# A change to a kernel

A Trainium2 kernel in Tile for eight cores. Each change is traced through the code before it is run; then its result is given, and at the end why.

## The inputs

From the reference program:

~~~python
kernel_name = 'mk_flamingo_gated_d2_seqx_r8_06e8e5'
~~~

The reference program's inputs, by name, type and shape, before any split over the cores:

~~~text
x: bfloat16 [32, 128, 128]
ctx_1024: bfloat16 [32, 128, 128]
g_xattn: bfloat16 [2]
g_ffn: bfloat16 [2]
L0_xattn_Wq: bfloat16 [128, 128]
L0_xattn_bq: bfloat16 [128]
L0_xattn_Wk: bfloat16 [128, 128]
L0_xattn_bk: bfloat16 [128]
L0_xattn_Wv: bfloat16 [128, 128]
L0_xattn_bv: bfloat16 [128]
L0_xattn_Wo: bfloat16 [128, 128]
L0_xattn_bo: bfloat16 [128]
L0_ffn_Wg: bfloat16 [128, 8]
L0_ffn_W1: bfloat16 [8, 128, 256]
L0_ffn_W2: bfloat16 [8, 256, 128]
L1_xattn_Wq: bfloat16 [128, 128]
L1_xattn_Wkv: bfloat16 [128, 256]
L1_ffn_gate_w: bfloat16 [8, 128]
L1_ffn_w1: bfloat16 [8, 128, 512]
L1_ffn_b1: bfloat16 [8, 512]
L1_ffn_w2: bfloat16 [8, 512, 128]
L1_ffn_b2: bfloat16 [8, 128]
~~~

## The kernel

This version passes the check below. Parts that the changes do not touch are left out, as marked.

~~~python
import numpy as np
import ml_dtypes
import concourse.bass as bass
import concourse.tile as tile
from concourse import mybir
from concourse.kernels.custom_comms.mesh import (
    tile_mesh_allgather_device,
    tile_mesh_alltoall_device,
)
BF = mybir.dt.bfloat16
F16 = mybir.dt.float16
F32 = mybir.dt.float32
I32 = mybir.dt.int32
U32 = mybir.dt.uint32
ACT = mybir.ActivationFunctionType
ALU = mybir.AluOpType
AX = mybir.AxisListType
NB = 4
P = 128
H = 16
E = 8
CAP = 512
KEY_SHIFT = 10
STEPS = (61200, 3600, 212, 13, 1, 0)
NS = len(STEPS) - 1
SAFE = 60.0
EXP_SET = "natural_log_exp_and_others"
USE_IF = True
IF_ENGINES = (mybir.EngineType.PE, mybir.EngineType.DVE, mybir.EngineType.Activation)
Y0_DVE = (6, 7)
DG_POOL = (3, 6)
SPLIT = 2
TOK_GROUPS = ((0, 2), (2, 4))
GROUPS = [list(range(8))]
def input_shard_spec():
    return {"x": (("core_a", "core_b", "hbm"), None, None),
            "ctx_1024": (("core_a", "core_b", "hbm"), None, None)}
def _consts():
    p = np.arange(P)
# ... lines 40 to 58 left out
    def pack(d, dt):
        off, cols, o = {}, [], 0
        for k, v in d.items():
            v = np.asarray(v, np.float64)
            off[k] = (o, o + v.shape[1])
            o += v.shape[1]
            cols.append(v)
        return np.ascontiguousarray(np.concatenate(cols, 1).astype(dt)), off
    return pack(a, ml_dtypes.bfloat16), pack(b, ml_dtypes.bfloat16), pack(f, np.float32)
def kernel(tc, ins, outs):
# ... lines 69 to 75 left out
    with st:
# ... lines 77 to 79 left out
        ps_s = st.enter_context(tc.psum_pool(name="ps_s", bufs=2))
        ps_a = st.enter_context(tc.psum_pool(name="ps_a", bufs=4))
        def T(shape, dt, name):
            return cp.tile(shape, dt, name=name)
        def W(shape, dt, name, bufs=2):
            return wk.tile(shape, dt, name=name, bufs=bufs)
        def PS(shape, dt, name):
            return ps_a.tile(shape, dt, name=name, tag="a")
        def BS(b):
            return slice(b * P, (b + 1) * P)
        ct = [T(s, F32 if i == 2 else BF, f"ct{i}") for i, (_, s, _) in enumerate(consts)]
        def C(i, k):
            o = consts[i][2][k]
            return ct[i][:, o[0]:o[1]]
# ... lines 94 to 102 left out
        wq1p = T([P, 2, 2, 64], BF, "wq1p")
# ... lines 104 to 137 left out
        gw_sb = T([E, P], BF, "gw_sb")
        nc.sync.dma_start(out=gw_sb[:], in_=ins["L1_ffn_gate_w"][:, :])
        b2_sb = T([E, P], BF, "b2_sb")
        nc.sync.dma_start(out=b2_sb[:], in_=ins["L1_ffn_b2"][:, :])
        w1_1 = T([P, E, 512], BF, "w1_1")
        nc.sync.dma_start(out=w1_1[:], in_=ins["L1_ffn_w1"][:, :, :].rearrange("e d f -> d e f"))
        w1_r = T([P, E, 512], BF, "w1_r")
        nc.sync.dma_start(out=w1_r[:], in_=ins["L1_ffn_w1"][:, P - 1:P, :].rearrange("e d f -> d e f").broadcast_to([P, E, 512]))
        w2_1 = T([P, E, 4, P], BF, "w2_1")
        nc.sync.dma_start(out=w2_1[:], in_=ins["L1_ffn_w2"][:, :, :].rearrange("e (p c) d -> p e c d", c=4))
        ident = C(0, "ident")
        ident32 = C(2, "ident32")
        ones_r = T([1, P], BF, "ones_r")
        nc.vector.memset(ones_r[:], 1.0)
        eps = T([P, 1], F32, "eps")
        nc.vector.memset(eps[:], 1e-5)
        eidx = T([P, NB, E], U32, "eidx")
        for e in range(E):
            nc.gpsimd.memset(eidx[:, :, e:e + 1], E - 1 - e)
        ident8 = T([P, P, E], BF, "ident8")
        nc.gpsimd.tensor_copy(ident8[:], ident.unsqueeze(2).to_broadcast([P, P, E]))
        mex = T([P, 2, P], BF, "mex")
        nc.gpsimd.memset(mex[:], 0.0)
        nc.gpsimd.tensor_tensor(w1_1[:], w1_1[:], w1_r[:], ALU.subtract)
        nc.sync.dma_start(out=w1_1[P - 1:P].rearrange("o e f -> o (e f)"), in_=ins["L1_ffn_b1"][:, :].rearrange("(o e) f -> o (e f)", o=1))
        xn_d = T([P, NB, P], BF, "xn_d")
        nc.gpsimd.memset(xn_d[:, :, P - 1:P], 1.0)
        class LN:
            def __init__(self, xs, name, raw=None):
                self.xs, self.raw, self.name = xs, raw, name
                self.mv = T([P, NB, 2], F32, "mv" + name)
                self.rstd = T([P, NB, 1], F32, "rstd" + name)
                self.xt = T([P, NB, P], BF, "xt" + name)
                self.xns, self.pl, self.st, self.nm, self.nb, self.ex = {}, {}, {}, {}, {}, {}
                if raw is not None:
                    self.pr = T([P, NB, E], F32, "pr" + name)
            def stats_only(self, b):
                stt = W([P, 6], F32, "stt", bufs=4)
                nc.vector.bn_stats(stt[:], self.xs[:, b, :])
                nc.vector.bn_aggr(self.mv[:, b, :], stt[:])
            def bn(self, b):
                self.st[b] = W([P, 6], F32, "stt", bufs=4)
                nc.vector.bn_stats(self.st[b][:], self.xs[:, b, :])
            def aggr(self, b):
                nc.vector.bn_aggr(self.mv[:, b, :], self.st[b][:])
            def stats(self, bs):
                for b in bs:
                    self.bn(b)
                for b in bs:
                    self.aggr(b)
            def rstds(self, r):
                nc.scalar.activation(self.rstd[:, r], self.mv[:, r, 1:2], ACT.Ln, bias=eps[:, 0:1])
                nc.scalar.activation(self.rstd[:, r], self.rstd[:, r], ACT.Exp, scale=-0.5)
            def negmax(self, r, pl):
                self.pl[r.start] = pl
                nm = W([P, r.stop - r.start, 1], F32, "nm")
                self.nm[r.start] = nm
                nc.vector.tensor_reduce(nm[:], pl, axis=AX.X, op=ALU.max, negate=True)
            def nbias(self, r):
                nb = W([P, r.stop - r.start, 1], F32, "nb")
                self.nb[r.start] = nb
                nc.vector.tensor_tensor(nb[:], self.nm[r.start][:], self.rstd[:, r], ALU.mult)
            def softmax_a(self, r):
                ex = W([P, r.stop - r.start, E], F32, "ex")
                self.ex[r.start] = ex
                for b in range(r.start, r.stop):
                    i = b - r.start
                    nc.scalar.activation(ex[:, i], self.pl[r.start][:, i], ACT.Exp, bias=self.nb[r.start][:, i], scale=self.rstd[:, b])
            def softmax_b(self, r):
                n = r.stop - r.start
                ex = self.ex[r.start]
                rs = W([P, n, 1], F32, "rs")
                nc.vector.tensor_reduce(rs[:], ex[:], axis=AX.X, op=ALU.add)
                yield
                nc.vector.reciprocal(rs[:], rs[:])
                yield
                nc.vector.tensor_tensor(self.pr[:, r], ex[:], rs[:].to_broadcast([P, n, E]), ALU.mult)
            def xn(self, b):
                self.xns[b] = W([P, P], BF, "xn", bufs=4)
                nc.vector.tensor_scalar(self.xns[b][:], self.xs[:, b, :], self.mv[:, b, 0:1], self.rstd[:, b, :], ALU.subtract, ALU.mult)
            def xn_t(self, b, pt):
                nc.tensor.transpose(pt, self.xns[b][:], ident)
        def kproj(wkp, bias, hf, kb):
            pk = PS([P, 512], F32, "pk")
            nc.tensor.matmul(pk[:], lhsT=wkp[:, hf].rearrange("p s r -> p (s r)"), rhs=ctxT[:], start=True, stop=True)
            nc.scalar.activation(kb[:, hf, :], pk[:], ACT.Identity, bias=bias)
        def kmask(kt, hf, kb):
            for j in range(4):
                nc.vector.tensor_scalar(kt[:, hf, j, :], kb[:, hf, :], C(2, "mask")[:, j:j + 1], None, ALU.mult)
        def vproj(wv, v):
            pv = PS([P, NB, P], F32, "pv")
            for b in range(NB):
                nc.tensor.matmul(pv[:, b, :], lhsT=ctxT[:, BS(b)], rhs=wv, start=True, stop=True)
            return lambda: nc.vector.tensor_copy(v[:].rearrange("p b h e -> p (b h) e")[:, :, 0:8], pv[:].rearrange("p b (h e) -> p (b h) e", e=8))
        vs = [T([P, NB, H, 9], BF, f"v{i}") for i in range(2)]
        for v in vs:
            nc.gpsimd.memset(v[:, :, :, 8:9], 1.0)
        def sqmax_a(src, name, pn, now=True):
            sq = W([P, 2, 512], BF, "sq")
            for hf in range(2):
                nc.gpsimd.tensor_tensor(sq[:, hf], src[:, hf], src[:, hf], ALU.mult)
            for hf in range(2):
                for b in range(NB):
                    nc.tensor.matmul(pn[:, hf * NB + b, :], lhsT=sq[:, hf, BS(b)], rhs=C(1, "hsel"), start=True, stop=True)
            mm = T([P, 1], F32, "sqm" + name)
            def rest():
                nc.vector.tensor_reduce(mm[:], pn.rearrange("p a h -> p (a h)"), axis=AX.X, op=ALU.max)
                return mm
            return rest() if now else rest
        def sqmax_b(mm, name, pm, now=True):
            nc.tensor.transpose(pm, mm[:], ident32)
            mx = T([1, 1], F32, "sqx" + name)
            def rest():
                nc.vector.tensor_reduce(mx[:], pm, axis=AX.X, op=ALU.max)
                return mx
            return rest() if now else rest
        class Attn:
            def __init__(self, ln, wqp, bq, kt, v, scale, name):
                self.ln, self.wqp, self.bq, self.kt, self.v, self.scale = ln, wqp, bq, kt, v, scale
                self.qt = T([P, 2, 512], BF, "qt" + name)
                self.flag = T([1, 1], I32, "flag" + name)
                self.name = name
                self.sT, self.pT, self.bankA, self.o = {}, {}, {}, {}
            def q(self, b, pq):
                for hf in range(2):
                    nc.tensor.matmul(pq[:, hf, :], lhsT=self.wqp[:, hf].rearrange("p s r -> p (s r)"), rhs=self.ln.xt[:, b, :], start=True, stop=True)
                nc.scalar.activation(self.qt[:, :, BS(b)], pq, ACT.Copy)
            def q_all(self, hf):
                pq = PS([P, 512], F32, "pqa")
                nc.tensor.matmul(pq[:], lhsT=self.wqp[:, hf].rearrange("p s r -> p (s r)"), rhs=self.ln.xt[:].rearrange("p b t -> p (b t)"), start=True, stop=True)
                nc.scalar.activation(self.qt[:, hf, :], pq[:], ACT.Identity, bias=self.bq[:, hf:hf + 1])
            def check(self, qmx, kmx):
                ok = W([1, 1], F32, "ok")
                nc.vector.tensor_tensor(ok[:], qmx[:], kmx[:], ALU.mult)
                nc.vector.tensor_scalar(self.flag[:], ok[:], (SAFE / self.scale) ** 2, None, ALU.is_gt)
            def redo(self, b):
                qt, kt = self.qt, self.kt
                if True:
                    for hf in range(2):
                        for s in range(2):
                            rs = slice(64 * s, 64 * s + 32)
                            sm = PS([P, 4, P], F32, "sm")
                            nc.tensor.matmul(sm[:], lhsT=qt[rs, hf, BS(b)], rhs=kt[rs, hf, :, BS(b)], start=True, stop=True)
                            nc.vector.tensor_reduce(mex[:, hf, 64 * s + 32:64 * s + 36], sm[:], axis=AX.X, op=ALU.max, negate=True)
                    pm = PS([P, 2, P], BF, "pm")
                    for hf in range(2):
                        nc.tensor.transpose(pm[:, hf, :], mex[:, hf, :], ident)
                    for s in range(2):
                        nc.vector.tensor_copy(qt[64 * s + 32:64 * s + 36, :, BS(b)], pm[64 * s + 32:64 * s + 36, :, :])
                for u in (2 * b, 2 * b + 1):
                    self.S(u)
                    self.exp(u)
                    self.av(u)
            def S(self, u):
                b, hf = u // 2, u % 2
                sT = ps_s.tile([P, 2, 4, P], F32, name="sT", tag="s")
                self.sT[u] = sT
                for j in range(4):
                    for s in range(2):
                        rs = slice(64 * s, 64 * s + 64)
                        nc.tensor.matmul(sT[:, s, j, :], lhsT=self.kt[rs, hf, j, BS(b)], rhs=self.qt[rs, hf, BS(b)], start=True, stop=True)
            def exp(self, u):
                pT = W([P, 8, P], BF, "pT", bufs=3)
                self.pT[u] = pT
                nc.scalar.activation(pT[:], self.sT[u][:].rearrange("p s j q -> p (s j) q"), ACT.Exp, scale=self.scale)
            def av(self, u):
                b, hf = u // 2, u % 2
                if u % 4 == 0:
                    self.bankA[b // 2] = PS([P, 512], F32, "bankA")
                po = self.bankA[b // 2][:, 0:288].rearrange("p (b h e) -> p b h e", b=2, h=H)
                for h in range(8):
                    nc.tensor.matmul(po[:, b % 2, hf * 8 + h, :], lhsT=self.pT[u][:, h, :], rhs=self.v[:, b, hf * 8 + h, :], start=True, stop=True)
            def norm(self, g):
                po = self.bankA[g][:, 0:288].rearrange("p (h e) -> p h e", e=9)
                rc = W([P, 2 * H, 1], F32, "rc")
                nc.vector.reciprocal(rc[:], po[:, :, 8:9])
                o = W([P, 2 * H, 8], BF if self.name == "0" else F32, "o" + self.name)
                nc.vector.tensor_tensor(o[:], po[:, :, 0:8], rc[:].to_broadcast([P, 2 * H, 8]), ALU.mult)
                self.o[g] = o[:].rearrange("p (b h) e -> p b (h e)", b=2)
        def tiebroken(pr, name):
            k = T([P, NB, E], F32, "tb" + name)
            nc.vector.tensor_scalar(k[:].bitcast(U32), pr[:].bitcast(U32), 0xFFFFFFF8, None, ALU.bitwise_and)
            nc.vector.tensor_tensor(k[:].bitcast(U32), k[:].bitcast(U32), eidx[:], ALU.bitwise_or)
            return k
        lnA = LN(x_sb, "a")
        lnA.stats(range(NB))
        lnA.rstds(slice(0, NB))
        pc = PS([P, NB, P], BF, "ptc")
        for b in range(NB):
            nc.tensor.transpose(pc[:, b, :], ctx_sb[:, b, :], ident)
# ... lines 328 to 360 left out
        tg = T([P, 4], F32, "tg")
        x1 = T([P, NB, P], F32, "x1")
        lnB = LN(x1, "b", raw=True)
# ... lines 364 to 370 left out
        fs = {}
        def hilo(src, hi, lo, name, p=P, scale=1.0):
            f = T([p, E], F32, name)
            nc.vector.tensor_scalar(f[:], src, scale, None, ALU.mult)
            yield
            nc.vector.tensor_copy(hi, f[:])
            yield
            nc.vector.tensor_tensor(lo, f[:], hi, ALU.subtract)
        def both(*gens):
            gens = list(gens)
            while gens:
                gens = [g for g in gens if next(g, gens) is None]
# ... lines 383 to 413 left out
        oTs, bankB = {}, {}
        R = lambda g: slice(2 * g, 2 * g + 2)
        pb3 = lambda ap: ap.rearrange("p (b d) -> p b d", b=2)
        def c_ot(g):
            pot = pb3(at0.bankA[g][:, 288:416].bitcast(BF))
            for i in range(2):
                nc.tensor.transpose(pot[:, i], at0.o[g][:, i], ident)
            oTs[g] = W([P, 2, P], BF, "oT")
            nc.vector.tensor_copy(oTs[g][:], pot)
        def c_px(g):
            bankB[g] = PS([P, 512], F32, "bankB")
            px = bankB[g][:, 0:272].rearrange("p (b d) -> p b d", b=2)
            for i in range(2):
                nc.tensor.matmul(px[:, i], lhsT=ones_r[:], rhs=bo2[:, 0:136], start=True, stop=False)
                nc.tensor.matmul(px[:, i, 128:136], lhsT=ones_r[:], rhs=bo2[:, 136:144], start=False, stop=False)
                for k in range(2):
                    nc.tensor.matmul(px[:, i, 128:136], lhsT=xrT[:, 2 * g + i], rhs=wc[:, k], start=False, stop=False)
                nc.tensor.matmul(px[:, i, 128:136], lhsT=oTs[g][:, i], rhs=wom[:, 136:144], start=False, stop=False)
                nc.tensor.matmul(px[:, i], lhsT=oTs[g][:, i], rhs=wom[:, 0:136], start=False, stop=True)
        pxv = lambda g: bankB[g][:, 0:272].rearrange("p (b d) -> p b d", b=2)
        def c_x1(g):
            nc.vector.scalar_tensor_tensor(x1[:, R(g)], pxv(g)[:, :, 0:128], tg[:, 0:1], x_sb[:, R(g)], ALU.mult, ALU.add)
        def c_nm(g):
            lnB.negmax(R(g), pxv(g)[:, :, 128:136])
        def c_key(g):
            nc.vector.tensor_scalar(key_i[:, R(g)], pr0[:, R(g)].bitcast(U32), KEY_SHIFT, None, ALU.logical_shift_right)
            nc.vector.tensor_copy(k16[:, R(g)].rearrange("p b e w -> p (b e) w"), key_i[:, R(g)].rearrange("p b e -> p (b e)").unsqueeze(2).to_broadcast([P, 2 * E, 16]))
        def c_kt(g):
            for i in range(2):
                nc.tensor.transpose(at0.bankA[g][:, i * P:(i + 1) * P], k16[:, 2 * g + i].rearrange("p e w -> p (e w)"), ident32)
        def c_krep(g):
            nc.scalar.activation(krep[:, R(g)], pb3(at0.bankA[g][:, 0:256]), ACT.Copy)
        def c_xn(g):
            pt = pb3(bankB[g][:, 272:400].bitcast(BF))
            for i in range(2):
                lnB.xn(2 * g + i)
            for i in range(2):
                lnB.xn_t(2 * g + i, pt[:, i])
            nc.vector.tensor_copy(lnB.xt[:, R(g)], pt)
            nc.vector.tensor_copy(key[:, R(g)], key_i[:, R(g)])
        def check(at, kb, pa, pb_, kmx=None):
            q_m = sqmax_a(at.qt[:], "q" + at.name, pa[0])
            k_m = None if kb is None else sqmax_a(kb[:], "k" + at.name, pa[1])
            yield
            q_x = sqmax_b(q_m, "q" + at.name, pb_[0])
            if kb is not None:
                kmx = sqmax_b(k_m, "k" + at.name, pb_[1])
            yield
            at.check(q_x, kmx)
# ... lines 463 to 483 left out
        kt1 = T([P, 2, 4, 512], BF, "kt1")
        kb1 = T([P, 2, 512], BF, "kb1")
        pk1 = ps_s.tile([P, 2, 512], F32, name="pk1", tag="s")
        for hf in range(2):
# ... lines 488 to 499 left out
        pv1 = ps_s.tile([P, 2, 512], F32, name="pv1", tag="s")
# ... lines 501 to 503 left out
        c8 = lambda ap: ap.rearrange("p (a h) -> p a h", h=8)
# ... lines 505 to 527 left out
        for _ in lnB.softmax_b(R(1)):
# ... lines 529 to 535 left out
        def fallback0(g):
# ... lines 537 to 541 left out
            c_x1(g)
            lnB.stats(range(2 * g, 2 * g + 2))
            c_nm(g)
            lnB.rstds(R(g))
            lnB.nbias(R(g))
            lnB.softmax_a(R(g))
            for _ in lnB.softmax_b(R(g)):
                pass
            c_key(g)
            c_kt(g)
            c_krep(g)
            c_xn(g)
        if USE_IF:
            f0 = nc.values_load(at0.flag[:], engines=IF_ENGINES, min_val=0, max_val=1)
            for g in range(2):
# ... lines 557 to 560 left out
        y0 = T([P, E, NB, P], BF, "y0")
        xtB = lnB.xt[:].rearrange("p b t -> p (b t)")
        hT0, py0 = {}, {}
        def ffn0_up(e):
            pu = ps_s.tile([P, 2, 512], F32, name="pu", tag="s")
            for c in range(2):
                nc.tensor.matmul(pu[:, c, :], lhsT=w1_0[:, e, :].rearrange("p (f c) -> p c f", c=2)[:, c, :], rhs=xtB, start=True, stop=True)
            hT0[e] = W([P, 2, 512], BF, "hT0", bufs=3)
            nc.scalar.activation(hT0[e][:], pu[:], ACT.Gelu)
        def ffn0_down(e, evac=True):
            py0[e] = PS([P, NB, P], F32, "py")
            for b in range(NB):
                for c in range(2):
                    nc.tensor.matmul(py0[e][:, b, :], lhsT=hT0[e][:, c, BS(b)], rhs=w2_0[:, e, c, :], start=c == 0, stop=c == 1)
            if evac or e not in Y0_DVE:
                ffn0_evac(e, True)
        def ffn0_evac(e, early=False):
            if e in Y0_DVE:
                early or nc.vector.tensor_copy(y0[:, e], py0[e][:])
            elif early:
                nc.scalar.activation(y0[:, e], py0[e][:], ACT.Copy)
        tb0 = tiebroken(pr0, "0")
        prg = T([P, NB, E], F32, "prg")
        nc.vector.tensor_scalar(prg[:], pr0[:], tg[:, 2:3], None, ALU.mult)
        kmask(kt1, 0, kb1)
        kmask(kt1, 1, kb1)
        thr = C(2, "thr0")
        junk = T([P, 512], BF, "junk")
        jk = T([P, 17], F32, "jk")
        mask16 = C(1, "mask16")
        pre = C(2, "pre0")
        ffn0_up(0)
        ffn0_up(1)
        for i in range(NS):
            cnt = T([P, 1], F16, f"cnt{i}")
            nc.vector.tensor_scalar(junk[:], kall[:], thr, 0.0, ALU.is_ge, ALU.add, accum_out=cnt[:])
            pct = PS([P, 16], F32, "pct")
            nc.tensor.matmul(pct[:], lhsT=cnt[:].to_broadcast([P, P]), rhs=mask16, start=True, stop=True)
            d = T([P, 1], F32, f"d{i}")
            nc.vector.tensor_scalar(jk[:, 0:16], pct[:], CAP - 0.5, 0.0, ALU.is_ge, ALU.add, accum_out=d[:])
            nthr = T([P, 1], F32, f"thr{i + 1}")
            nc.vector.scalar_tensor_tensor(nthr[:], d[:], float(STEPS[i]), pre, ALU.mult, ALU.add)
            if i + 1 < NS:
                npre = T([P, 1], F32, f"pre{i + 1}")
                nc.vector.tensor_tensor(npre[:], nthr[:], C(2, "dw")[:, i + 1:i + 2], ALU.add)
                pre = npre[:]
            thr = nthr[:]
            ffn0_down(i)
            if i + 2 < E:
                ffn0_up(i + 2)
        tall = T([P, 8, 1], F32, "tall")
        tile_mesh_allgather_device(tc, tall[:], thr, "R p f -> S p R f", replica_groups=GROUPS)
        gsum = T([E, 1], F32, "gsum")
        nc.vector.tensor_reduce(gsum[:], gw_sb[:], axis=AX.X, op=ALU.add)
        nc.vector.tensor_scalar(gsum[:], gsum[:], 1.0 / P, None, ALU.mult)
        gwc = T([E, P], F32, "gwc")
        nc.vector.tensor_scalar(gwc[:], gw_sb[:], gsum[:], None, ALU.subtract)
        pg = PS([P, E], F32, "pg")
        nc.tensor.transpose(pg[:], gwc[:], ident32[0:E, 0:E])
        lnD_raw = T([P, E], F32, "gwT")
        nc.vector.tensor_copy(lnD_raw[:], pg[:])
        for e in range(NS, E):
            ffn0_down(e, evac=False)
            if e + 2 < E:
                ffn0_up(e + 2)
        nc.scalar.preload_act_table_set(EXP_SET)
        pn1 = PS([P, 64], F32, "pn1")
        km1 = sqmax_a(kb1[:], "k1", pn1[:].rearrange("p (a h) -> p a h", h=8))
        pm1 = PS([1, P], F32, "pm1")
        kmx1 = sqmax_b(km1, "k1", pm1[:])
        sel = T([P, NB, E], F32, "sel")
        nc.vector.tensor_tensor(sel[:], key[:], tall[:].rearrange("p e o -> p o e").to_broadcast([P, NB, E]), ALU.is_ge)
        val = T([P, NB, E], F32, "val")
        nc.vector.scalar_tensor_tensor(val[:], sel[:], 2.0 ** -60, tb0[:], ALU.add, ALU.mult)
        best = T([P, NB, 1], F32, "best")
        nc.vector.tensor_reduce(best[:], val[:], axis=AX.X, op=ALU.max)
        for e in range(NS, E):
            ffn0_evac(e)
        gate = T([P, NB, E], BF, "gate0")
        def gate_b(b):
            nc.vector.scalar_tensor_tensor(gate[:, b], val[:, b], best[:, b], prg[:, b], ALU.is_equal, ALU.mult)
        x2 = T([P, NB, P], F32, "x2")
        lnC = LN(x2, "c")
        x3 = T([P, NB, P], F32, "x3")
        at1 = Attn(lnC, wq1p, None, kt1, vs[1], 128 ** -0.5, "1")
        pbank, pqs, dgs = {}, {}, {}
        pzs = {}
        def p0_dve(b):
            gate_b(b)
            dgs[b] = W([P, P, E], BF, "dg8")
            nc.vector.tensor_tensor(dgs[b][:], ident8[:], gate[:, b:b + 1, :].to_broadcast([P, P, E]), ALU.mult)
        def p0_pe(b, i=0):
            if i == 0:
                pbank[b] = PS([P, 512], F32, "pbank")
            else:
                pbank[b] = pbank[b - 1]
            pzs[b] = pbank[b][:, i * P:(i + 1) * P]
            for e in range(E):
                nc.tensor.matmul(pzs[b], lhsT=dgs[b][:, :, e], rhs=y0[:, e, b, :], start=e == 0, stop=e == E - 1)
        def p1(b0, b1):
            nc.vector.tensor_tensor(x2[:, b0:b1], pbank[b0][:, 0:(b1 - b0) * P].rearrange("p (b d) -> p b d", b=b1 - b0), x1[:, b0:b1], ALU.add)
            lnC.stats(range(b0, b1))
        def p_t(b0, b1):
            n = b1 - b0
            pt = pbank[b0][:, 256:256 + 64 * n].bitcast(BF).rearrange("p (b d) -> p b d", b=n)
            for b in range(b0, b1):
                lnC.xn(b)
                lnC.xn_t(b, pt[:, b - b0])
            nc.vector.tensor_copy(lnC.xt[:, b0:b1], pt)
        def p_q(b0, b1):
            n = b1 - b0
            pq = PS([P, 2, n * P], F32, "pq")
            for hf in range(2):
                nc.tensor.matmul(pq[:, hf], lhsT=wq1p[:, hf].rearrange("p s r -> p (s r)"), rhs=lnC.xt[:, b0:b1].rearrange("p b t -> p (b t)"), start=True, stop=True)
            nc.scalar.activation(at1.qt[:, :, b0 * P:b1 * P], pq[:], ACT.Copy)
        lnD = LN(x3, "d", raw=True)
        pr1 = lnD.pr
        xrs = {}
        def d_x3(g):
            at1.norm(g)
            nc.vector.scalar_tensor_tensor(x3[:, R(g)], at1.o[g], tg[:, 1:2], x2[:, R(g)], ALU.mult, ALU.add)
            bankB[g] = PS([P, 512], F32, "bankB")
            for i in range(2):
                nc.tensor.transpose(bankB[g][:, i * P:(i + 1) * P], x3[:, 2 * g + i, :], ident32)
            lnD.stats(range(2 * g, 2 * g + 2))
        def d_raw(g):
            xrs[g] = W([P, 2, P], F32, "xr")
            nc.scalar.activation(xrs[g][:], pb3(bankB[g][:, 0:256]), ACT.Copy)
        def d_lg(g):
            lg = bankB[g][:, 256:272].rearrange("p (b e) -> p b e", b=2)
            for i in range(2):
                nc.tensor.matmul(lg[:, i], lhsT=xrs[g][:, i], rhs=lnD_raw[:], start=True, stop=True)
            lnD.negmax(R(g), lg)
        def d_xn(g):
            pt = pb3(bankB[g][:, 272:400].bitcast(BF))
            for i in range(2):
                b = 2 * g + i
                nc.vector.tensor_scalar(xn_d[:, b, 0:P - 1], x3[:, b, 0:P - 1], lnD.mv[:, b, 0:1], lnD.rstd[:, b, :], ALU.subtract, ALU.mult)
                nc.tensor.transpose(pt[:, i], xn_d[:, b, :], ident)
            nc.vector.tensor_copy(lnD.xt[:, R(g)], pt)
        p0_dve(0)
        p0_pe(0)
        p0_dve(1)
        p0_pe(1)
        p1(0, 1)
        lnC.rstds(slice(0, 1))
        p0_dve(2)
        p0_pe(2)
        p_t(0, 1)
        p_q(0, 1)
        p1(1, 2)
        lnC.rstds(slice(1, 2))
        at1.S(0)
        p0_dve(3)
        p0_pe(3, 1)
        at1.S(1)
        at1.exp(0)
        p_t(1, 2)
        p_q(1, 2)
        p1(2, 4)
        at1.exp(1)
        at1.S(2)
        at1.av(0)
        lnC.rstds(slice(2, 4))
        at1.exp(2)
        at1.S(3)
        at1.av(1)
        p_t(2, 4)
        at1.exp(3)
        p_q(2, 4)
        at1.av(2)
        at1.S(4)
        at1.exp(4)
        at1.av(3)
        at1.S(5)
        at1.exp(5)
        d_x3(0)
        at1.av(4)
        at1.S(6)
        at1.exp(6)
        at1.av(5)
        ck = check(at1, None, (c8(bankB[0][:, 400:464]),), (bankB[0][0:1, 272:400],), kmx1)
        at1.S(7)
        d_raw(0)
        lnD.rstds(R(0))
        at1.exp(7)
        at1.av(6)
        d_lg(0)
        lnD.nbias(R(0))
        lnD.softmax_a(R(0))
        at1.av(7)
        next(ck)
        d_x3(1)
        for _ in lnD.softmax_b(R(0)):
            pass
        next(ck)
        d_raw(1)
        lnD.rstds(R(1))
        next(ck, None)
        d_xn(0)
        d_lg(1)
        lnD.nbias(R(1))
        lnD.softmax_a(R(1))
        d_xn(1)
        for _ in lnD.softmax_b(R(1)):
            pass
        def fallback1(g):
            for b in (2 * g, 2 * g + 1):
                at1.redo(b)
            d_x3(g)
            d_raw(g)
            lnD.rstds(R(g))
            d_lg(g)
            lnD.nbias(R(g))
            lnD.softmax_a(R(g))
            for _ in lnD.softmax_b(R(g)):
                pass
            d_xn(g)
        if USE_IF:
            f1 = nc.values_load(at1.flag[:], engines=IF_ENGINES, min_val=0, max_val=1)
            for g in range(2):
                with tc.If(f1 == 1, preferred_fallthrough_block=False):
                    fallback1(g)
        xtD = lnD.xt[:].rearrange("p b t -> p (b t)")
        def gate_weights():
            tb1 = tiebroken(pr1, "1")
            m1 = T([P, NB, 1], F32, "t1")
            nc.vector.tensor_reduce(m1[:], tb1[:], axis=AX.X, op=ALU.max)
            k2 = T([P, NB, E], F32, "k2")
            nc.vector.tensor_tensor(k2[:], tb1[:], m1[:].to_broadcast([P, NB, E]), ALU.is_lt)
            nc.vector.tensor_tensor(k2[:], k2[:], tb1[:], ALU.mult)
            m2 = T([P, NB, 1], F32, "t2")
            nc.vector.tensor_reduce(m2[:], k2[:], axis=AX.X, op=ALU.max)
            g1 = T([P, NB, E], F32, "g1")
            nc.vector.tensor_tensor(g1[:], tb1[:], m2[:].to_broadcast([P, NB, E]), ALU.is_ge)
            nc.vector.tensor_tensor(g1[:], g1[:], pr1[:], ALU.mult)
            sm = T([P, NB, 1], F32, "t3")
            nc.vector.tensor_reduce(sm[:], g1[:], axis=AX.X, op=ALU.add)
            nc.vector.tensor_scalar(sm[:], sm[:], 1e-9, None, ALU.add)
            nc.vector.reciprocal(sm[:], sm[:])
            nc.vector.tensor_scalar(sm[:], sm[:], tg[:, 3:4], None, ALU.mult)
            nc.vector.tensor_tensor(g1[:], g1[:], sm[:].to_broadcast([P, NB, E]), ALU.mult)
            nc.vector.tensor_copy(g1b[:], g1[:])
            return g1
        g1b = T([P, NB, E], BF, "g1b")
        def bias2():
            pgt = PS([E, NB, P], BF, "pgt")
            for b in range(NB):
                nc.tensor.transpose(pgt[:, b, :], g1b[:, b, :], ident)
            g1T = T([E, NB, P], BF, "g1T")
            nc.vector.tensor_copy(g1T[:], pgt[:])
            pb2 = PS([P, NB, P], F32, "pb2")
            for b in range(NB):
                nc.tensor.matmul(pb2[:, b, :], lhsT=g1T[:, b, :], rhs=b2_sb[:], start=True, stop=True)
            nc.vector.tensor_tensor(x4[:], pb2[:], x3[:], ALU.add)
        x4 = T([P, NB, P], F32, "x4")
        hT1, up_done = {}, {}
        mine = T([P, NB, P], BF, "mine")
        def up1(seg, cc):
            e, b0, b1 = seg
            n = (b1 - b0) * P
            if cc == 0:
                hT1[seg] = W([P, 4, 512], BF, "hT1", bufs=3)
            pu = ps_s.tile([P, 2, 512], F32, name="pu1", tag="s")
            for c2 in range(2):
                c = 2 * cc + c2
                nc.tensor.matmul(pu[:, c2, 0:n], lhsT=w1_1[:, e, :].rearrange("p (f c) -> p c f", c=4)[:, c, :], rhs=xtD[:, b0 * P:b1 * P], start=True, stop=True)
            nc.scalar.activation(hT1[seg][:, 2 * cc:2 * cc + 2, 0:n], pu[:, :, 0:n], ACT.Gelu)
        def down1(seg):
            e, b0, b1 = seg
            py = PS([P, b1 - b0, P], F32, "py1")
            for b in range(b0, b1):
                for c in range(4):
                    nc.tensor.matmul(py[:, b - b0, :], lhsT=hT1[seg][:, c, BS(b - b0)], rhs=w2_1[:, e, c, :], start=c == 0, stop=c == 3)
            for b in range(b0, b1):
                seen[b] += 1
                nc.vector.scalar_tensor_tensor(mine[:, b, :] if seen[b] == E else x4[:, b, :], py[:, b - b0, :], g1[:, b, e:e + 1],
                                               x4[:, b, :], ALU.mult, ALU.add)
            if seen[b0] == E:
                send(b0, b1)
        def send(b0, b1):
            n = (b1 - b0) * P
            every = T([P, 8, n], BF, f"every{b0}")
            tile_mesh_allgather_device(tc, every[:], mine[:, b0:b1].rearrange("p b d -> p (b d)"), "R p f -> S p R f", replica_groups=GROUPS)
            oview = out[:, :, :].rearrange("(r b) p d -> p b r d", r=8)
            eview = every[:].rearrange("p r (b d) -> p b r d", b=b1 - b0)
            for b in range(b0, b1):
                nc.sync.dma_start(out=oview[:, b], in_=eview[:, b - b0])
        seen = [0] * NB
        segs = [(e, 0, NB) for e in range(E - SPLIT)]
        segs += [(e, b0, b1) for b0, b1 in TOK_GROUPS for e in range(E - SPLIT, E)]
        items = [(seg, cc) for seg in segs for cc in range(2)]
        up1(*items[0])
        up1(*items[1])
        g1 = gate_weights()
        late = None
        for i, (seg, cc) in enumerate(items):
            if i and i + 1 < len(items):
                up1(*items[i + 1])
            if i == 1:
                bias2()
            if cc == 0 and late:
                down1(late)
            late = seg if cc else None
        down1(late)
~~~

## The check

Each version is built for the chip and then run in the instruction-level simulator with its race detector on. The run must end, and the outputs must be finite and agree with the reference within bounds. A version can fail by a data race, a semaphore race, a deadlock, NaN or inf, wrong values, a read of memory that it has not written, or a refusal by the build. The simulator fills memory that was never written with NaN and refuses most reads of bytes that still belong to an earlier tile. Tile gives a tile its slot at its first write; tiles of one tag take their slots in the order in which the code first writes them, while other ready work may be reordered; a deadlock over slots is found when the kernel is built.

## Change 1, to the kernel above

~~~diff
--- before.py
+++ after.py
@@ -27,7 +27,7 @@
 EXP_SET = "natural_log_exp_and_others"
 USE_IF = True
 IF_ENGINES = (mybir.EngineType.PE, mybir.EngineType.DVE, mybir.EngineType.Activation)
-Y0_DVE = (6, 7)
+Y0_DVE = (4, 5)
 DG_POOL = (3, 6)
 SPLIT = 2
 TOK_GROUPS = ((0, 2), (2, 4))
@@ -149,6 +149,8 @@
         ident32 = C(2, "ident32")
         ones_r = T([1, P], BF, "ones_r")
         nc.vector.memset(ones_r[:], 1.0)
+        mhalf = T([P, NB, 1], F32, "mhalf")
+        nc.gpsimd.memset(mhalf[:], -0.5)
         eps = T([P, 1], F32, "eps")
         nc.vector.memset(eps[:], 1e-5)
         eidx = T([P, NB, E], U32, "eidx")
@@ -185,7 +187,11 @@
                     self.bn(b)
                 for b in bs:
                     self.aggr(b)
-            def rstds(self, r):
+            def rstds(self, r, act=False):
+                if not act:
+                    nc.gpsimd.tensor_scalar(self.rstd[:, r], self.mv[:, r, 1:2], 1e-5, None, ALU.add)
+                    nc.gpsimd.tensor_tensor(self.rstd[:, r], self.rstd[:, r], mhalf[:, r], ALU.pow)
+                    return
                 nc.scalar.activation(self.rstd[:, r], self.mv[:, r, 1:2], ACT.Ln, bias=eps[:, 0:1])
                 nc.scalar.activation(self.rstd[:, r], self.rstd[:, r], ACT.Exp, scale=-0.5)
             def negmax(self, r, pl):
@@ -252,12 +258,13 @@
                 return mx
             return rest() if now else rest
         class Attn:
-            def __init__(self, ln, wqp, bq, kt, v, scale, name):
+            def __init__(self, ln, wqp, bq, kt, v, scale, name, split=False):
+                self.split = split
                 self.ln, self.wqp, self.bq, self.kt, self.v, self.scale = ln, wqp, bq, kt, v, scale
                 self.qt = T([P, 2, 512], BF, "qt" + name)
                 self.flag = T([1, 1], I32, "flag" + name)
                 self.name = name
-                self.sT, self.pT, self.bankA, self.o = {}, {}, {}, {}
+                self.sT, self.pT, self.bankA, self.o, self.banks = {}, {}, {}, {}, {}
             def q(self, b, pq):
                 for hf in range(2):
                     nc.tensor.matmul(pq[:, hf, :], lhsT=self.wqp[:, hf].rearrange("p s r -> p (s r)"), rhs=self.ln.xt[:, b, :], start=True, stop=True)
@@ -274,12 +281,12 @@
                 qt, kt = self.qt, self.kt
                 if True:
                     for hf in range(2):
+                        sm = ps_s.tile([P, 2, 4, P], F32, name="sm", tag="s")
                         for s in range(2):
                             rs = slice(64 * s, 64 * s + 32)
-                            sm = PS([P, 4, P], F32, "sm")
-                            nc.tensor.matmul(sm[:], lhsT=qt[rs, hf, BS(b)], rhs=kt[rs, hf, :, BS(b)], start=True, stop=True)
-                            nc.vector.tensor_reduce(mex[:, hf, 64 * s + 32:64 * s + 36], sm[:], axis=AX.X, op=ALU.max, negate=True)
-                    pm = PS([P, 2, P], BF, "pm")
+                            nc.tensor.matmul(sm[:, s], lhsT=qt[rs, hf, BS(b)], rhs=kt[rs, hf, :, BS(b)], start=True, stop=True)
+                        nc.vector.tensor_reduce(mex[:, hf].rearrange("p (s r) -> p s r", s=2)[:, :, 32:36], sm[:], axis=AX.X, op=ALU.max, negate=True)
+                    pm = ps_s.tile([P, 2, P], BF, name="pm", tag="s")
                     for hf in range(2):
                         nc.tensor.transpose(pm[:, hf, :], mex[:, hf, :], ident)
                     for s in range(2):
@@ -302,11 +309,18 @@
                 nc.scalar.activation(pT[:], self.sT[u][:].rearrange("p s j q -> p (s j) q"), ACT.Exp, scale=self.scale)
             def av(self, u):
                 b, hf = u // 2, u % 2
-                if u % 4 == 0:
-                    self.bankA[b // 2] = PS([P, 512], F32, "bankA")
-                po = self.bankA[b // 2][:, 0:288].rearrange("p (b h e) -> p b h e", b=2, h=H)
+                if u % 4 == 0 or (self.split and u == 6):
+                    self.alloc(b)
+                po = self.po(b)
                 for h in range(8):
-                    nc.tensor.matmul(po[:, b % 2, hf * 8 + h, :], lhsT=self.pT[u][:, h, :], rhs=self.v[:, b, hf * 8 + h, :], start=True, stop=True)
+                    nc.tensor.matmul(po[:, hf * 8 + h, :], lhsT=self.pT[u][:, h, :], rhs=self.v[:, b, hf * 8 + h, :], start=True, stop=True)
+            def alloc(self, b):
+                self.bankA[b // 2] = self.banks[b] = PS([P, 512], F32, "bankA")
+                if not self.split or b == 0:
+                    self.banks[b + 1] = self.banks[b]
+            def po(self, b):
+                i = 0 if self.split and b >= 2 else b % 2
+                return self.banks[b][:, 144 * i:144 * i + 144].rearrange("p (h e) -> p h e", e=9)
             def norm(self, g):
                 po = self.bankA[g][:, 0:288].rearrange("p (h e) -> p h e", e=9)
                 rc = W([P, 2 * H, 1], F32, "rc")
@@ -314,6 +328,13 @@
                 o = W([P, 2 * H, 8], BF if self.name == "0" else F32, "o" + self.name)
                 nc.vector.tensor_tensor(o[:], po[:, :, 0:8], rc[:].to_broadcast([P, 2 * H, 8]), ALU.mult)
                 self.o[g] = o[:].rearrange("p (b h) e -> p b (h e)", b=2)
+            def norm1(self, b):
+                po = self.po(b)
+                rc = W([P, H, 1], F32, "rc1")
+                nc.vector.reciprocal(rc[:], po[:, :, 8:9])
+                o = W([P, H, 8], F32, "o1b")
+                nc.vector.tensor_tensor(o[:], po[:, :, 0:8], rc[:].to_broadcast([P, H, 8]), ALU.mult)
+                return o[:].rearrange("p h e -> p (h e)")
         def tiebroken(pr, name):
             k = T([P, NB, E], F32, "tb" + name)
             nc.vector.tensor_scalar(k[:].bitcast(U32), pr[:].bitcast(U32), 0xFFFFFFF8, None, ALU.bitwise_and)
@@ -542,7 +563,7 @@
             c_x1(g)
             lnB.stats(range(2 * g, 2 * g + 2))
             c_nm(g)
-            lnB.rstds(R(g))
+            lnB.rstds(R(g), True)
             lnB.nbias(R(g))
             lnB.softmax_a(R(g))
             for _ in lnB.softmax_b(R(g)):
@@ -572,18 +593,32 @@
             for b in range(NB):
                 for c in range(2):
                     nc.tensor.matmul(py0[e][:, b, :], lhsT=hT0[e][:, c, BS(b)], rhs=w2_0[:, e, c, :], start=c == 0, stop=c == 1)
-            if evac or e not in Y0_DVE:
-                ffn0_evac(e, True)
-        def ffn0_evac(e, early=False):
+            if evac:
+                ffn0_evac(e)
+        def ffn0_evac(e):
             if e in Y0_DVE:
-                early or nc.vector.tensor_copy(y0[:, e], py0[e][:])
-            elif early:
+                nc.vector.tensor_copy(y0[:, e], py0[e][:])
+            else:
                 nc.scalar.activation(y0[:, e], py0[e][:], ACT.Copy)
         tb0 = tiebroken(pr0, "0")
         prg = T([P, NB, E], F32, "prg")
         nc.vector.tensor_scalar(prg[:], pr0[:], tg[:, 2:3], None, ALU.mult)
         kmask(kt1, 0, kb1)
         kmask(kt1, 1, kb1)
+        gsum = T([E, 1], F32, "gsum")
+        nc.vector.tensor_reduce(gsum[:], gw_sb[:], axis=AX.X, op=ALU.add)
+        pn1 = PS([P, 64], F32, "pn1")
+        km1 = sqmax_a(kb1[:], "k1", pn1[:].rearrange("p (a h) -> p a h", h=8))
+        nc.vector.tensor_scalar(gsum[:], gsum[:], 1.0 / P, None, ALU.mult)
+        pm1 = PS([1, P], F32, "pm1")
+        kmx1 = sqmax_b(km1, "k1", pm1[:], False)
+        gwc = T([E, P], F32, "gwc")
+        nc.vector.tensor_scalar(gwc[:], gw_sb[:], gsum[:], None, ALU.subtract)
+        kmx1 = kmx1()
+        pg = PS([P, E], F32, "pg")
+        nc.tensor.transpose(pg[:], gwc[:], ident32[0:E, 0:E])
+        lnD_raw = T([P, E], F32, "gwT")
+        nc.vector.tensor_copy(lnD_raw[:], pg[:])
         thr = C(2, "thr0")
         junk = T([P, 512], BF, "junk")
         jk = T([P, 17], F32, "jk")
@@ -605,50 +640,36 @@
                 nc.vector.tensor_tensor(npre[:], nthr[:], C(2, "dw")[:, i + 1:i + 2], ALU.add)
                 pre = npre[:]
             thr = nthr[:]
-            ffn0_down(i)
+            ffn0_down(i, evac=i not in Y0_DVE)
             if i + 2 < E:
                 ffn0_up(i + 2)
         tall = T([P, 8, 1], F32, "tall")
         tile_mesh_allgather_device(tc, tall[:], thr, "R p f -> S p R f", replica_groups=GROUPS)
-        gsum = T([E, 1], F32, "gsum")
-        nc.vector.tensor_reduce(gsum[:], gw_sb[:], axis=AX.X, op=ALU.add)
-        nc.vector.tensor_scalar(gsum[:], gsum[:], 1.0 / P, None, ALU.mult)
-        gwc = T([E, P], F32, "gwc")
-        nc.vector.tensor_scalar(gwc[:], gw_sb[:], gsum[:], None, ALU.subtract)
-        pg = PS([P, E], F32, "pg")
-        nc.tensor.transpose(pg[:], gwc[:], ident32[0:E, 0:E])
-        lnD_raw = T([P, E], F32, "gwT")
-        nc.vector.tensor_copy(lnD_raw[:], pg[:])
-        for e in range(NS, E):
-            ffn0_down(e, evac=False)
-            if e + 2 < E:
-                ffn0_up(e + 2)
-        nc.scalar.preload_act_table_set(EXP_SET)
-        pn1 = PS([P, 64], F32, "pn1")
-        km1 = sqmax_a(kb1[:], "k1", pn1[:].rearrange("p (a h) -> p a h", h=8))
-        pm1 = PS([1, P], F32, "pm1")
-        kmx1 = sqmax_b(km1, "k1", pm1[:])
+        ffn0_down(5, evac=False)
+        ffn0_up(7)
+        ffn0_evac(4)
         sel = T([P, NB, E], F32, "sel")
         nc.vector.tensor_tensor(sel[:], key[:], tall[:].rearrange("p e o -> p o e").to_broadcast([P, NB, E]), ALU.is_ge)
         val = T([P, NB, E], F32, "val")
         nc.vector.scalar_tensor_tensor(val[:], sel[:], 2.0 ** -60, tb0[:], ALU.add, ALU.mult)
         best = T([P, NB, 1], F32, "best")
         nc.vector.tensor_reduce(best[:], val[:], axis=AX.X, op=ALU.max)
-        for e in range(NS, E):
-            ffn0_evac(e)
+        ffn0_evac(5)
+        nc.vector.tensor_tensor(val[:], val[:], best[:].to_broadcast([P, NB, E]), ALU.is_equal)
+        ffn0_down(6)
         gate = T([P, NB, E], BF, "gate0")
-        def gate_b(b):
-            nc.vector.scalar_tensor_tensor(gate[:, b], val[:, b], best[:, b], prg[:, b], ALU.is_equal, ALU.mult)
+        nc.vector.tensor_tensor(gate[:], val[:], prg[:], ALU.mult)
+        ffn0_down(7)
+        nc.scalar.preload_act_table_set(EXP_SET)
         x2 = T([P, NB, P], F32, "x2")
         lnC = LN(x2, "c")
         x3 = T([P, NB, P], F32, "x3")
-        at1 = Attn(lnC, wq1p, None, kt1, vs[1], 128 ** -0.5, "1")
+        at1 = Attn(lnC, wq1p, None, kt1, vs[1], 128 ** -0.5, "1", split=True)
         pbank, pqs, dgs = {}, {}, {}
         pzs = {}
         def p0_dve(b):
-            gate_b(b)
-            dgs[b] = W([P, P, E], BF, "dg8")
-            nc.vector.tensor_tensor(dgs[b][:], ident8[:], gate[:, b:b + 1, :].to_broadcast([P, P, E]), ALU.mult)
+            dgs[b] = W([P, P, E], BF, "dg8", bufs=4)
+            (nc.gpsimd if b == 3 else nc.vector).tensor_tensor(dgs[b][:], ident8[:], gate[:, b:b + 1, :].to_broadcast([P, P, E]), ALU.mult)
         def p0_pe(b, i=0):
             if i == 0:
                 pbank[b] = PS([P, 512], F32, "pbank")
@@ -667,22 +688,33 @@
                 lnC.xn(b)
                 lnC.xn_t(b, pt[:, b - b0])
             nc.vector.tensor_copy(lnC.xt[:, b0:b1], pt)
-        def p_q(b0, b1):
+        def p_q(b0, b1, dve=True):
             n = b1 - b0
             pq = PS([P, 2, n * P], F32, "pq")
             for hf in range(2):
                 nc.tensor.matmul(pq[:, hf], lhsT=wq1p[:, hf].rearrange("p s r -> p (s r)"), rhs=lnC.xt[:, b0:b1].rearrange("p b t -> p (b t)"), start=True, stop=True)
-            nc.scalar.activation(at1.qt[:, :, b0 * P:b1 * P], pq[:], ACT.Copy)
+            if dve:
+                nc.vector.tensor_copy(at1.qt[:, :, b0 * P:b1 * P], pq[:])
+            else:
+                nc.scalar.activation(at1.qt[:, :, b0 * P:b1 * P], pq[:], ACT.Copy)
         lnD = LN(x3, "d", raw=True)
         pr1 = lnD.pr
         xrs = {}
         def d_x3(g):
             at1.norm(g)
             nc.vector.scalar_tensor_tensor(x3[:, R(g)], at1.o[g], tg[:, 1:2], x2[:, R(g)], ALU.mult, ALU.add)
-            bankB[g] = PS([P, 512], F32, "bankB")
-            for i in range(2):
-                nc.tensor.transpose(bankB[g][:, i * P:(i + 1) * P], x3[:, 2 * g + i, :], ident32)
             lnD.stats(range(2 * g, 2 * g + 2))
+        def d_x3b(b):
+            o = at1.norm1(b)
+            nc.vector.scalar_tensor_tensor(x3[:, b], o, tg[:, 1:2], x2[:, b], ALU.mult, ALU.add)
+            lnD.stats(range(b, b + 1))
+        def d_tr(g, bs):
+            if g not in bankB1:
+                bankB1[g] = PS([P, 512], F32, "bankB")
+            bankB[g] = bankB1[g]
+            for b in bs:
+                nc.tensor.transpose(bankB[g][:, (b % 2) * P:(b % 2 + 1) * P], x3[:, b, :], ident32)
+        bankB1 = {}
         def d_raw(g):
             xrs[g] = W([P, 2, P], F32, "xr")
             nc.scalar.activation(xrs[g][:], pb3(bankB[g][:, 0:256]), ACT.Copy)
@@ -691,7 +723,7 @@
             for i in range(2):
                 nc.tensor.matmul(lg[:, i], lhsT=xrs[g][:, i], rhs=lnD_raw[:], start=True, stop=True)
             lnD.negmax(R(g), lg)
-        def d_xn(g):
+        def d_xn(g, evac=True):
             pt = pb3(bankB[g][:, 272:400].bitcast(BF))
             for i in range(2):
                 b = 2 * g + i
@@ -702,74 +734,73 @@
         p0_pe(0)
         p0_dve(1)
         p0_pe(1)
+        p0_dve(3)
+        p0_dve(2)
         p1(0, 1)
         lnC.rstds(slice(0, 1))
-        p0_dve(2)
         p0_pe(2)
-        p_t(0, 1)
-        p_q(0, 1)
         p1(1, 2)
         lnC.rstds(slice(1, 2))
+        p_t(0, 1)
+        p_q(0, 1, dve=False)
+        p0_pe(3, 1)
         at1.S(0)
-        p0_dve(3)
-        p0_pe(3, 1)
+        at1.alloc(0)
+        p_t(1, 2)
+        at1.exp(0)
         at1.S(1)
-        at1.exp(0)
-        p_t(1, 2)
         p_q(1, 2)
         p1(2, 4)
+        lnC.rstds(slice(2, 4))
         at1.exp(1)
         at1.S(2)
         at1.av(0)
-        lnC.rstds(slice(2, 4))
+        p_t(2, 4)
         at1.exp(2)
+        p_q(2, 4)
         at1.S(3)
         at1.av(1)
-        p_t(2, 4)
         at1.exp(3)
-        p_q(2, 4)
+        at1.S(4)
         at1.av(2)
-        at1.S(4)
         at1.exp(4)
+        at1.S(5)
         at1.av(3)
-        at1.S(5)
         at1.exp(5)
         d_x3(0)
+        lnD.rstds(R(0))
+        at1.S(6)
         at1.av(4)
-        at1.S(6)
         at1.exp(6)
+        d_tr(0, (0, 1))
+        d_raw(0)
+        d_xn(0)
+        at1.S(7)
         at1.av(5)
-        ck = check(at1, None, (c8(bankB[0][:, 400:464]),), (bankB[0][0:1, 272:400],), kmx1)
-        at1.S(7)
-        d_raw(0)
-        lnD.rstds(R(0))
         at1.exp(7)
-        at1.av(6)
         d_lg(0)
         lnD.nbias(R(0))
         lnD.softmax_a(R(0))
-        at1.av(7)
+        ck = check(at1, None, (c8(bankB[0][:, 400:464]),), (bankB[0][0:1, 272:400],), kmx1)
         next(ck)
-        d_x3(1)
+        d_x3b(2)
+        next(ck)
+        at1.av(6)
+        next(ck, None)
         for _ in lnD.softmax_b(R(0)):
             pass
-        next(ck)
-        d_raw(1)
-        lnD.rstds(R(1))
-        next(ck, None)
-        d_xn(0)
-        d_lg(1)
-        lnD.nbias(R(1))
-        lnD.softmax_a(R(1))
-        d_xn(1)
-        for _ in lnD.softmax_b(R(1)):
-            pass
+        at1.av(7)
         def fallback1(g):
             for b in (2 * g, 2 * g + 1):
                 at1.redo(b)
-            d_x3(g)
+            if g == 0:
+                d_x3(0)
+            else:
+                d_x3b(2)
+                d_x3b(3)
+            lnD.rstds(R(g), True)
+            d_tr(g, (2 * g, 2 * g + 1))
             d_raw(g)
-            lnD.rstds(R(g))
             d_lg(g)
             lnD.nbias(R(g))
             lnD.softmax_a(R(g))
@@ -778,9 +809,21 @@
             d_xn(g)
         if USE_IF:
             f1 = nc.values_load(at1.flag[:], engines=IF_ENGINES, min_val=0, max_val=1)
-            for g in range(2):
-                with tc.If(f1 == 1, preferred_fallthrough_block=False):
-                    fallback1(g)
+            with tc.If(f1 == 1, preferred_fallthrough_block=False):
+                fallback1(0)
+        d_x3b(3)
+        lnD.rstds(R(1))
+        d_tr(1, (2, 3))
+        d_raw(1)
+        d_xn(1)
+        d_lg(1)
+        lnD.nbias(R(1))
+        lnD.softmax_a(R(1))
+        for _ in lnD.softmax_b(R(1)):
+            pass
+        if USE_IF:
+            with tc.If(f1 == 1, preferred_fallthrough_block=False):
+                fallback1(1)
         xtD = lnD.xt[:].rearrange("p b t -> p (b t)")
         def gate_weights():
             tb1 = tiebroken(pr1, "1")
@@ -816,16 +859,14 @@
         x4 = T([P, NB, P], F32, "x4")
         hT1, up_done = {}, {}
         mine = T([P, NB, P], BF, "mine")
-        def up1(seg, cc):
+        def up1(seg):
             e, b0, b1 = seg
             n = (b1 - b0) * P
-            if cc == 0:
-                hT1[seg] = W([P, 4, 512], BF, "hT1", bufs=3)
-            pu = ps_s.tile([P, 2, 512], F32, name="pu1", tag="s")
-            for c2 in range(2):
-                c = 2 * cc + c2
-                nc.tensor.matmul(pu[:, c2, 0:n], lhsT=w1_1[:, e, :].rearrange("p (f c) -> p c f", c=4)[:, c, :], rhs=xtD[:, b0 * P:b1 * P], start=True, stop=True)
-            nc.scalar.activation(hT1[seg][:, 2 * cc:2 * cc + 2, 0:n], pu[:, :, 0:n], ACT.Gelu)
+            hT1[seg] = W([P, 4, 256], BF, "hT1", bufs=4)
+            pu = ps_s.tile([P, 4, 256], F32, name="pu1", tag="s")
+            for c in range(4):
+                nc.tensor.matmul(pu[:, c, 0:n], lhsT=w1_1[:, e, :].rearrange("p (f c) -> p c f", c=4)[:, c, :], rhs=xtD[:, b0 * P:b1 * P], start=True, stop=True)
+            nc.scalar.activation(hT1[seg][:, :, 0:n], pu[:, :, 0:n], ACT.Gelu)
         def down1(seg):
             e, b0, b1 = seg
             py = PS([P, b1 - b0, P], F32, "py1")
@@ -847,19 +888,14 @@
             for b in range(b0, b1):
                 nc.sync.dma_start(out=oview[:, b], in_=eview[:, b - b0])
         seen = [0] * NB
-        segs = [(e, 0, NB) for e in range(E - SPLIT)]
-        segs += [(e, b0, b1) for b0, b1 in TOK_GROUPS for e in range(E - SPLIT, E)]
-        items = [(seg, cc) for seg in segs for cc in range(2)]
-        up1(*items[0])
-        up1(*items[1])
+        items = [(e, 0, 2) for e in range(E)] + [(e, 2, 4) for e in range(E - SPLIT)]
+        items += [(e, b, b + 1) for b in (2, 3) for e in range(E - SPLIT, E)]
+        up1(items[0])
+        up1(items[1])
         g1 = gate_weights()
-        late = None
-        for i, (seg, cc) in enumerate(items):
-            if i and i + 1 < len(items):
-                up1(*items[i + 1])
+        for i in range(1, len(items) + 1):
+            if i + 1 < len(items):
+                up1(items[i + 1])
             if i == 1:
                 bias2()
-            if cc == 0 and late:
-                down1(late)
-            late = seg if cc else None
-        down1(late)
+            down1(items[i - 1])
~~~

### Trace

1. Hunks, in order.
- `Y0_DVE` becomes (4, 5).
- `mhalf` [P,4,1] F32 is added, set by Pool.
- `rstds` runs on Pool with add and pow unless `act=True`.
- `Attn` gains `split`, `banks`, `alloc`, `po`, `norm1`; `sm` and `pm` move from tag "a" to tag "s".
- `fallback0` passes True.
- `ffn0_evac` is simplified; `gsum`, `pn1`, `pm1`, `pg` move ahead of the threshold loop; py4 and py5 are evacuated late.
- The gate becomes two whole-tile `tensor_tensor`; "dg8" gets bufs=4, and block 3 is built on Pool.
- `p_q` may evacuate on DVE; `d_x3b` and `d_tr` are new; the attention sequence is reordered.
- The two `If(f1)` blocks are separated by group 1's tail.
- `up1` uses [P,4,256] tiles; `items` is rebuilt, giving three output gathers.

2. Pool `rstds`: `tensor_scalar(self.rstd[:, r], self.mv[:, r, 1:2], 1e-5, None, ALU.add)`, then pow with `mhalf[:, r]`. All operands are SBUF, shapes [P,n,1]. `mhalf` is written whole by the Pool memset before `lnA.rstds`. The second op reads only partitions its own Q7 core wrote, so the cross-core hazard does not arise. (var+eps)^-0.5 has a positive base and equals exp(-0.5 ln). The Trainium skill does not say whether pow exists on Pool, so a refusal stays a residual risk.

3. Can a Pool op land inside an If loaded only on PE, DVE and Activation? `fallback0` calls `lnB.rstds(R(g), True)` and `fallback1` calls `lnD.rstds(R(g), True)`; both take the Ln/Exp branch. The rest of the printed `fallback1` is PE, DVE and ACT. Part of `fallback0` is left out.

4. Bank maps. at0 is not split: `alloc(0)` sets banks[0], banks[1]; u=4 calls `alloc(2)`, setting banks[2], banks[3]; `po` picks columns 0:144 or 144:288, the same 288 as before. at1 is split: u=0 gives banks[0,1]; u=4 gives banks[2]; u=6 gives banks[3]. For b=2 and b=3 the index is 0, so `norm1` reads 0:144, exactly what `av(4),av(5)` and `av(6),av(7)` wrote. `norm(0)` reads 0:288, filled by u=0..3.

5. The stand-alone `at1.alloc(0)` makes a tile, and `av(0)` calls `alloc(0)` again. Does the first one hold a slot? It is never written, and a slot is taken at first write, so it occupies none; nobody reads it either, since banks[0] is rebound before the matmuls.

6. Redo tiles. `sm` is [P,2,4,P] F32, 4 KiB, two banks; `sm[:, s]` is 512 fp32, one bank, so the row tiles at partitions 0 and 64 use different banks. The reduction writes `mex[...][:, :, 32:36]`, shape [P,2,4], columns 32:36 and 96:100 as before. One instruction reads two banks, which the Trainium skill's page "Advanced Engine Details and Errata" allows on trn2. `pm` is smaller than the "s" slot, and `sm` is finished when `mex` is written.

7. FFN0. Loop i=0..3: ACT evacuates py. i=4: `evac=4 not in Y0_DVE` is False, so py4 stays. Then down(5), up(7), DVE evac 4, later evac 5; down(6) and down(7) evacuate on ACT. All eight `y0[:, e]` are written before `p0_pe`. hT0 has three slots: up(7) follows down(4) in code and takes its slot. Tag "a" at the worst holds py4, py5 and a rotating pair; evac 5 sits behind the threshold gather on DVE, but that gather depends on `thr`, which needs neither py5 nor a later bank. No cycle.

8. Moved check values: `kmx1 = sqmax_b(km1, "k1", pm1[:], False)` returns `rest`, and `kmx1 = kmx1()` runs before use. `pn1` and `pm1` are read then free. `gwc` and `lnD_raw` keep their order: reduce, scale, subtract, transpose, copy.

9. Gate: `val` becomes (val == best), then times `prg`. The same product as the former fused op, `best` computed from the old `val` first; Tile orders the in-place write. `dgs[3]` on Pool reads only SBUF.

10. Tag "a" in the attention sequence, by first write: pbank0, pbank1, pbank2, pq(0,1), pq(1,2), bankA0, pq(2,4), bankA for b=2, bankB0, bankA for b=3. pq(1,2) can take pbank0's slot: its last read is the `p_t(0,1)` copy, earlier. bankA0 can take the second: pbank1's last reads are in `p_t(1,2)`. pq(2,4) follows pq(0,1)'s ACT evacuation. bankA for b=2 can take pbank2's slot, since `p_t(2,4)` has copied it. bankB0 and bankA for b=3 can take slots of pq's and bankA0, already read. No wait points forward.

11. PSUM contents. pbank2: group 2 finishes its eight matmuls before group 3's `start=True` clears the bits, so completed data stay. Transposes use F32 columns 256:384, outside 0:256. bankB0: `d_tr` 0:256, `d_xn` 272:400, `d_lg` 256:272, then the check at 400:464 and 272:400. The check reuses `pt` columns after `d_xn(0)` copied them to `lnD.xt`; Tile's tracking orders that write after the copy.

12. Rings. pT has three: exp(3) follows av(0), exp(4) follows av(1), exp(7) follows av(4). sT has two: S(2) follows exp(0), S(7) follows exp(5). p_q(2,4) precedes S(4). The check runs after every column of `qt` is written. `next` three times reaches `at.check` before `values_load`.

13. If blocks. At `fallback1(0)`, live tag "a" banks are bankB0 and banks[3] (read later by `d_x3b(3)`); redo adds one bankA: three of four. `alloc(0)` does not rebind banks[3]. At `fallback1(1)`: bankB1[1] plus two new banks, three of four. `d_tr` reuses the held `bankB1[g]`, and x3, rstd and xn are recomputed in order; the group 1 tail is complete before the second If.

14. FFN1. `pu` is [P,4,256] F32, two banks; a 256-column output fills half a bank, never crossing. Each matmul starts and stops. hT1 with four slots sees at most three live. `items`: 8 for (0,2), 6 for (2,4), then (6,2,3),(7,2,3),(6,3,4),(7,3,4). seen[0]=8 sends (0,2); seen[2]=6 then 8 sends (2,3); seen[3] sends (3,4). down1 lags up1 by two, and the final trip does the last item. `bias2` fills x4 before the first down1.

15. Gather buffers: every0 4096 B, every2 and every3 2048 B each, the same total as two of 4096. Names differ, and `eview` with b=1 is [P,1,8,128]. The gather's own semaphores are inside an imported routine that is not printed. dg8 grows 4096 B, hT1 shrinks 4096 B, so SBUF growth is near 1.2 KiB; the total cannot be formed.

16. Nothing traced fails. The riskiest new access is `d_x3b(3)` reading banks[3] across the first If; it closes on `self.banks[b + 1] = self.banks[b]` touching only banks[1] there. Residual doubts are pow on Pool and the extra gather. A pass is forecast.

Verdict before the run: it passes the check (chance of passing: 77 in 100).

### Result

The version passed the check.

## Why change 1 passed

A near version deadlocked:

~~~text
concourse.bass_interp.DeadlockException: Deadlock detected!
Tile sm_1551 (needed by I-1550, BassTileConditionalBlock from kernel.py::812) is waiting for a slot of tag 'a' of pool 'ps_a' (bufs=4); only 2 of that tag's slots are held (by bankA_1514, bankB_1452), but this control-flow block can't start until as many are free as its body uses.
If the tiles on a line above must be live at the same time, raise bufs= for their tag or give some of them another tag.
Core 0, ins I-1698, InstReciprocal from kernel.py::334 deadlocked waiting for instruction I-1550, BassTileConditionalBlock from kernel.py::812 to start in instruction I-1698
[cut]
~~~

From that version to this one:

~~~diff
--- before.py
+++ after.py
@@ -282,10 +282,10 @@
                 if True:
                     for hf in range(2):
+                        sm = ps_s.tile([P, 2, 4, P], F32, name="sm", tag="s")
                         for s in range(2):
                             rs = slice(64 * s, 64 * s + 32)
-                            sm = PS([P, 4, P], F32, "sm")
-                            nc.tensor.matmul(sm[:], lhsT=qt[rs, hf, BS(b)], rhs=kt[rs, hf, :, BS(b)], start=True, stop=True)
-                            nc.vector.tensor_reduce(mex[:, hf, 64 * s + 32:64 * s + 36], sm[:], axis=AX.X, op=ALU.max, negate=True)
-                    pm = PS([P, 2, P], BF, "pm")
+                            nc.tensor.matmul(sm[:, s], lhsT=qt[rs, hf, BS(b)], rhs=kt[rs, hf, :, BS(b)], start=True, stop=True)
+                        nc.vector.tensor_reduce(mex[:, hf].rearrange("p (s r) -> p s r", s=2)[:, :, 32:36], sm[:], axis=AX.X, op=ALU.max, negate=True)
+                    pm = ps_s.tile([P, 2, P], BF, name="pm", tag="s")
                     for hf in range(2):
                         nc.tensor.transpose(pm[:, hf, :], mex[:, hf, :], ident)
~~~

The delicate place is the first `If(f1)`. By then `av(6)` and `av(7)` have filled a "bankA" tile that `d_x3b(3)` reads only after the block, and `d_tr(0, (0, 1))` has written `bankB1[0]`, which `d_tr` inside the block uses again. Two of the four slots of tag "a" are therefore held when the block must start.

The deciding rule is in the message: the block "can't start until as many are free as its body uses". In the near version `fallback1(0)` also took `PS([P, 4, P], F32, "sm")` and `PS([P, 2, P], BF, "pm")` from tag "a", besides the "bankA" of `av(0)`. Two free slots did not suffice; the exact count wanted is not printed. The message names the cycle: the block waits for a slot, while I-1698, an InstReciprocal (by the code likely that of `norm1`, called by `d_x3b(3)`), waits for the block to start.

`sm = ps_s.tile([P, 2, 4, P], F32, name="sm", tag="s")` and the same move for `pm` leave one new tag "a" tile in that body, so two free slots are enough. Tag "s" has two slots, and by the printed order its last two tiles, those of `S(6)` and `S(7)`, have been read by `exp` before the block.

In the kernel before the change `sm` was also in tag "a", but both blocks stood after `d_xn(1)` and the second softmax, so no "bankA" was read across them.

On a chip. No chip run of this version is shown, and a pass in the simulator leaves that open.

The trace in hindsight. Step 13 decided it: it counted bankB0 and banks[3] held, then one added bankA, "three of four", and the message names the same two holders. The trace did not say that this count depends on the move of `sm` and `pm` that step 6 describes, nor the rule that a block waits for all its slots at once; step 16 closed the risk on the rebinding of `banks`. The pass settles the build's acceptance of pow on Pool and the third gather. Step 3 noted that part of `fallback0` is left out.

To carry over. When a conditional block is moved between the write and the last read of a tile that its body does not use, add the slots of that tag held across the block to the new tiles of that tag in its body, and compare the sum with `bufs`, because the block "can't start until as many are free as its body uses".
